# A change to a kernel

A Trainium2 kernel in raw Bass. Each change is traced through the code before it is run; then its result is given, and at the end why.

## The inputs

From the reference program:

~~~python
kernel_name = 'mk_prb_d1_jaxref_r8_7d6433'
~~~

The reference program's inputs, by name, type and shape:

~~~text
L0_attn_x: float32 [8, 512, 128]
L0_attn_W_Q: float32 [128, 128]
L0_attn_W_K: float32 [128, 128]
L0_attn_W_V: float32 [128, 128]
L0_attn_W_O: float32 [128, 128]
L0_ffn_Wg: float32 [8, 128]
L0_ffn_W1: float32 [8, 352, 128]
L0_ffn_W2: float32 [8, 128, 352]
L0_ffn_W3: float32 [8, 352, 128]
~~~

## The kernel

This version passes the check below. Parts that the changes do not touch are left out, as marked.

~~~python
from contextlib import ExitStack
import concourse.bass as bass
# ... lines 3 to 8 stand in the diff
P = 128
B, L, D = 8, 512, 128
H, HD = 16, 8
NT = L // P
TILES = B * NT
E, HID, TOPK = 8, 352, 2
EPS = 1e-5
G = 4
GROUPS = H // G
STEPS = GROUPS * NT
PAIRS = H // 2
TERMS = 6
ROWS = 2 * TERMS * HD
MROWS = 2 * 3
# ... lines 23 to 39 stand in the diff
    for _u in USES:
        if active(_b, _u):
            ORDER[(_b, _u[2], _u[3])] = len(ORDER)
def at(base, slope, d):
    return base + slope * d if not isinstance(d, int) else base + slope * d
def block_kernel(nc, x, w_q, w_k, w_v, w_o, w_g, w1, w2, w3, cos_t, sin_t, out):
    with ExitStack() as ctx:
        def sb(name, shape, dt=F32):
            return ctx.enter_context(nc.sbuf_tensor(name, shape, dt))
        def sem(name):
            return ctx.enter_context(nc.semaphore(name))
        ps = ctx.enter_context(nc.psum_tensor("ps", [P, 8, 512], F32))
        ps_s = ps[:, 0:2, :]
        ps_m = ps[:, 2:6, :]
# ... lines 54 to 61 stand in the diff
        woT = sb("woT", [P, D])
        cos_sb, sin_sb = sb("cos_sb", [P, L]), sb("sin_sb", [P, L])
        ident = sb("ident", [P, P])
        ident_bf = sb("ident_bf", [P, P], BF16)
        w1_sb = sb("w1_sb", [P, E, HID])
        w3_sb = sb("w3_sb", [P, E, HID])
        w2_sb = sb("w2_sb", [P, E, 3, D])
# ... lines 69 to 71 left out
        xn = sb("xn", [P, NT, D])
        xnT = sb("xnT", [P, L])
        v_stage = sb("v_stage", [P, NT, D])
        v_st = [sb(f"v_st{i}", [P, NT, H, 32]) for i in range(2)]
        rope_a, rope_b = sb("rope_a", [P, 2, L]), sb("rope_b", [P, 2, L])
        rest = sb("rest", [P, 2, L])
        parts = sb("parts", [P, 2, 3, L], BF16)
# ... lines 79 to 84 left out
        probs = sb("probs", [P, 8, L])
        ctx_sb = sb("ctx_sb", [P, L])
# ... lines 87 to 102 stand in the diff
        rot_made = sem("rot_made")
        scores_made, probs_made = sem("scores_made"), sem("probs_made")
        pv_done, ctx_copied = sem("pv_done"), sem("ctx_copied")
        max_scores, max_found = sem("max_scores"), sem("max_found")
        max_split, max_rows = sem("max_split"), sem("max_rows")
# ... lines 108 to 119 stand in the diff
        out_dram = out.rearrange("b (t p) d -> b p t d", p=P)
        def wait(eng, semaphore, value):
            if not isinstance(value, int):
                value = eng.to_reg(value)
# ... lines 124 to 133 stand in the diff
            for s in range(5):
                step(0, s, 0)
            with eng.Fori(0, (B - 2) // 2) as it:
                for u in (0, 1):
                    for s in range(5, STEPS):
                        step(u, s, it * 2)
                    for s in range(5):
# ... lines 141 to 150 stand in the diff
            for src, dst in ((w_q, wqT[:]), (w_k, wkT[:]), (w_v, wvg[:, 0:D]), (w_g, wvg[:, D:D + E]), (w_o, woT[:]),
                             (cos_t, cos_sb[:]), (sin_t, sin_sb[:])):
# ... lines 153 to 158 stand in the diff
                sp.dma_start(w2_sb[0:n, :, c, :], w2[h0:h0 + n]).then_inc(ffn_w_loaded, 16)
            def step(b, s, d):
# ... lines 161 to 179 left out
                for u in USES:
                    if u[0] == s and u[2] == "maxT" and active(b, u):
                        grp, n = GROUPS * b + u[3], use_no(b, "maxT", u[3], d)
                        wait(sp, misc_emptied, n + 1)
                        pb = (b + u[3] // GROUPS) % 2
# ... lines 185 to 195 stand in the diff
            pe.wait_ge(consts, 3)
            pe.wait_ge(rot_made, 1)
            def shared(b, u, d):
# ... lines 199 to 219 left out
                                                woT[:], start=True, stop=True)
                elif kind == "xnT":
# ... lines 222 to 227 stand in the diff
                        last = nc.tensor.matmul(ps_misc[:, t * (D + E):(t + 1) * (D + E)],
                                                xnT[:, (t0 + t) * P:(t0 + t + 1) * P], wvg[:], start=True, stop=True)
# ... lines 230 to 233 left out
            def step(b, s, d):
# ... lines 235 to 268 left out
                if 0 <= n < STEPS * B:
# ... lines 270 to 274 left out
                    if pk == 0 and pg == 0:
                        pe.wait_ge(v_placed, at(n // STEPS + 1, 1, d))
                    for j in range(G):
                        last = nc.tensor.matmul(ps_ctx[32 * j:32 * j + 32, :], v_st[pb][:, pk, G * pg + j, :],
                                                probs[:, 4 * (ps_ % 2) + j, :], start=(pk == 0), stop=(pk == NT - 1))
# ... lines 280 to 339 stand in the diff
                kind, rel = u[2], u[3]
                if kind not in ("maxT", "ctxnT", "xnT", "v0", "v1"):
# ... lines 342 to 344 left out
                if kind == "maxT":
                    if GROUPS * b + rel >= 1:
                        act.wait_ge(max_rows, at(32 * (GROUPS * b + rel), 32 * GROUPS, d))
                    nc.scalar.copy(mrow[:], ps_misc.bitcast(BF16)[0:3 * G, 0:L]).then_inc(misc_emptied, 1)
# ... lines 349 to 356 stand in the diff
                    if kind == "v0" and b + rel >= 1:
# ... lines 358 to 365 stand in the diff
                    t0, t1 = (0, NT) if b == -2 else (NT, TILES)
                    act.wait_ge(var_made, b + 3)
                    nc.scalar.activation(root[:, t0:t1], var[:, t0:t1], ACT.Sqrt).then_inc(root_made, 1)
                def exps(j0):
                    for j in (j0, j0 + 1):
                        n = 4 * (STEPS * b + s) + j
                        if j % 4 == 0 and n >= 8:
                            act.wait_ge(pv_done, at(n // 4 - 1, STEPS, d))
                        act.wait_ge(scores_made, at(n + 1, 4 * STEPS, d))
                        nc.scalar.activation(probs[:, n % 8, :], ps_s[:, j % 2, :], ACT.Exp,
                                             scale=float(HD) ** -0.5).then_inc(probs_made, 1)
                if live:
                    exps(0)
                pb, psn = (b, s - 1) if s else (b - 1, STEPS - 1)
                for u in USES:
# ... lines 381 to 428 stand in the diff
            def link(ins, per=None):
                ins.then_inc(dve_seq, 1)
# ... lines 431 to 446 left out
            def statistics(no, t0, t1):
# ... lines 448 to 467 left out
                dve.wait_ge(stat_seq, 3 * no + 3)
            def layer_norm(b, d):
                if b == -2:
                    dve.wait_ge(x_first, 16)
# ... lines 472 to 477 stand in the diff
                                                   mv[:, nt, 0], rstd[:, nt], ALU.subtract, ALU.mult)
                last.then_inc(xn_made, 1)
            def shared(b, u, d):
# ... lines 481 to 485 left out
                if kind == "ctxT":
# ... lines 487 to 490 left out
                    nc.vector.tensor_tensor(
                        ctxn[:, :, g * G * HD:(g + 1) * G * HD].rearrange("p q (j c) -> p q j c", j=G),
                        t4[:, :, :, 0:HD], ctx_r[:].rearrange("p q (j one) -> p q j one", one=1).to_broadcast(
# ... lines 494 to 501 stand in the diff
                    dst = (rope_a if kind in "qk" else rope_b)[:, 0 if kind[0] == "q" else 1, :]
                    nc.vector.tensor_tensor(dst, ps_misc[:], (cos_sb if kind in "qk" else sin_sb)[:],
                                            ALU.mult).then_inc(misc_emptied, 1)
            def step(b, s, d):
                g, kb = s // NT, s % NT
                grp = GROUPS * b + g + 2
                if 0 <= grp < GROUPS * B:
                    if kb == 0 and grp >= 2:
                        dve.wait_ge(max_split, at(grp - 1, GROUPS, d))
                    for half in (0, 1):
                        m = 2 * (NT * grp + kb) + half
                        dve.wait_ge(max_scores, at(m + 1, 2 * STEPS, d))
                        nc.vector.tensor_reduce(negm[:, g % 2, 2 * half:2 * half + 2, kb],
                                                ps_m[:, 2 * half:2 * half + 2, :], axis=AX.X, op=ALU.max,
                                                negate=True).then_inc(max_found, 1)
                if s == 0 and b == -1:
                    dve.wait_ge(x_rest, 16 * (B - 1))
# ... lines 519 to 590 stand in the diff
            def then(ins):
                made[0] += 1
                ins.then_inc(pool_seq, 1)
                pool.wait_ge(pool_seq, made[0])
# ... lines 595 to 598 left out
            for i in (0, 1):
                then(nc.gpsimd.memset(k_st[i][:], 0.0))
                for hh, base, sign in ((0, 2, -1), (1, -3, 1)):
                    v = k_st[i][ROWS:P, hh:H:2, :]
# ... lines 603 to 612 stand in the diff
                for ss in range(STEPS):
                    if ss % NT == 0 and 0 <= GROUPS * bb + ss // NT + 1 < GROUPS * B:
# ... lines 615 to 623 left out
            def step(b, s, d):
# ... lines 625 to 638 left out
                if s == 1 and 0 <= b + 1 < B:
# ... lines 640 to 643 left out
                    for t in range(NT):
                        last = nc.gpsimd.tensor_copy(v_st[(b + 1) % 2][:, t, :, 0:HD],
# ... lines 646 to 653 stand in the diff
                        wait(pool, terms_written, at(2 * TERMS * 16 * (b + 2), 2 * TERMS * 16, d))
                    i = 0
                    for qk, kind in ((0, "qrot"), (1, "krot")):
# ... lines 657 to 663 left out
                        if qk == 0:
# ... lines 665 to 682 stand in the diff
    import concourse.bacc as bacc
# ... lines 684 to 702 left out
~~~

## The check

Each version is built for the chip and then run in the instruction-level simulator with its race detector on. The run must end, and the outputs must be finite and agree with the reference within bounds. A version can fail by a data race, a semaphore race, a deadlock, NaN or inf, wrong values, a read of memory that it has not written, or a refusal by the build. The simulator fills memory that was never written with NaN and refuses most reads of bytes that still belong to an earlier tile. The race detector takes semaphore waits and drains, with what follows from them, as order. Queue order serves between TensorE's matmuls and transposes, except in the row-tile case below; on another engine it does not order a compute instruction's write after an earlier compute instruction's read, whatever the distance. It also counts as data races, when nothing orders them, two engines on one PSUM bank and 32-partition quadrant, reads included; two matmuls from different row tiles of one tiling mode into one bank and quadrant; and two Pool instructions in which different Q7 cores both read or both write the same 16 partitions, the cores being counted from each operand's start partition. A wait on an engine's compute instruction covers its earlier compute instructions. Most reads of SBUF or PSUM bytes last written under another tensor's name are refused, padding included.

## Change 1, to the kernel above

~~~diff
--- before.py
+++ after.py
@@ -3,6 +3,7 @@
 from concourse import mybir
 F32 = mybir.dt.float32
 BF16 = mybir.dt.bfloat16
+I32 = mybir.dt.int32
 ALU = mybir.AluOpType
 ACT = mybir.ActivationFunctionType
 AX = mybir.AxisListType
@@ -23,17 +24,24 @@
 Q_TERMS = [0, 1, 2, 0, 1, 0]
 K_TERMS = [0, 0, 0, 1, 1, 2]
 CH = [(0, 128), (128, 128), (256, 96)]
+XT = (TOPK * TILES * P + E * (P - 1)) // P
+XT += -XT % 4
+ROW = D + 1
 USES = [
     (1, "A", "maxT", 1), (2, "A", "ctxT", -1), (3, "A", "ctxnT", -1), (4, "A", "out", -1),
     (5, "A", "maxT", 2), (6, "A", "ctxT", 0), (7, "A", "xnT", 2),
     (8, "A", "v0", 2), (8, "B", "v1", 2), (9, "A", "maxT", 3), (10, "A", "ctxT", 1), (10, "B", "q", 2),
     (11, "A", "qrot", 2), (11, "B", "k", 2), (12, "A", "krot", 2), (13, "A", "maxT", 4), (14, "A", "ctxT", 2),
 ]
-PREP = ("xnT", "v0", "v1", "q", "qrot", "k", "krot")
+PER_BATCH = len(USES)
+COUNT = (7, "B", "count", 0)
+USES.insert(9, COUNT)
 def active(b, use):
     _, _, kind, rel = use
     if kind in ("maxT", "ctxT"):
         return 0 <= GROUPS * b + rel < GROUPS * B
+    if kind == "count":
+        return b == B - 2
     return 0 <= b + rel < B
 ORDER = {}
 for _b in range(-2, B + 1):
@@ -54,8 +62,8 @@
         ps_ctx = ps[:, 6, :]
         ps_misc = ps[:, 7, :]
         x_sb = sb("x_sb", [P, TILES, D])
-        xnT_all = sb("xnT_all", [P, TILES * P])
-        logits = sb("logits", [P, TILES, E])
+        rows = sb("rows", [P, TILES, ROW])
+        logits = sb("logits", [P, E, TILES])
         wqT, wkT = sb("wqT", [P, D]), sb("wkT", [P, D])
         wqr, wkr = sb("wqr", [P, D]), sb("wkr", [P, D])
         wvg = sb("wvg", [P, D + E])
@@ -87,16 +95,42 @@
         ctx_r = sb("ctx_r", [P, NT, G])
         ctxn = sb("ctxn", [P, NT, D])
         ctxnT = sb("ctxnT", [P, L])
-        r_e = sb("r_e", [P, TILES, E])
-        r_s = sb("r_s", [P, TILES, E])
-        r_rank = sb("r_rank", [P, TILES, E])
-        r_cmp = sb("r_cmp", [P, TILES, E])
-        r_one = sb("r_one", [P, TILES])
-        cw = sb("cw", [P, TILES, E])
-        xcur = [sb(f"xcur{i}", [P, P]) for i in range(2)]
-        gate = [sb(f"gate{i}", [P, HID]) for i in range(2)]
-        hid = [sb(f"hid{i}", [P, HID]) for i in range(2)]
-        hidT = [sb(f"hidT{i}", [P, 3, P]) for i in range(2)]
+        r_e, r_s, r_eq = sb("r_e", [P, E, TILES]), sb("r_s", [P, E, TILES]), sb("r_eq", [P, E, TILES])
+        r_first, r_second = sb("r_first", [P, E, TILES]), sb("r_second", [P, E, TILES])
+        r_top = sb("r_top", [P, 2, TILES])
+        r_at = sb("r_at", [P, TILES])
+        r_sum = sb("r_sum", [P, TILES])
+        r_w = sb("r_w", [P, 2, TILES])
+        r_mask = sb("r_mask", [P, E, TILES], BF16)
+        r_cum = sb("r_cum", [P, E, TILES])
+        r_zero = sb("r_zero", [P, E * TILES])
+        cum_e = sb("cum_e", [P, E + 1])
+        n_e, tl_e, tinc_e, off_e = (sb(n, [P, E]) for n in ("n_e", "tl_e", "tinc_e", "off_e"))
+        r_cmp = sb("r_cmp", [P, E, TILES])
+        ex_cmp = sb("ex_cmp", [1, XT, E - 1])
+        ex_f = sb("ex_f", [1, XT])
+        ex_i = sb("ex_i", [1, XT], I32)
+        slot_f, slot = sb("slot_f", [P, 2, TILES]), sb("slot", [P, 2, TILES], I32)
+        io_i = sb("io_i", [P, XT], I32)
+        io_e = sb("io_e", [P, E])
+        io_n = sb("io_n", [P, TILES])
+        io_x = sb("io_x", [P, XT])
+        dest = sb("dest", [P, TILES], I32)
+        before = sb("before", [P, P], BF16)
+        ones_bf = sb("ones_bf", [P, P], BF16)
+        blank = sb("blank", [P, 8, ROW])
+        xt = [sb(f"xt{i}", [P, ROW]) for i in range(4)]
+        xT = [xn[:, i, :] for i in range(2)]
+        gate = [rest[:].rearrange("p k l -> p (k l)")[:, HID * i:HID * (i + 1)] for i in range(2)]
+        flat = parts[:].rearrange("p k t l -> p (k t l)").bitcast(F32)
+        hid = [flat[:, HID * i:HID * (i + 1)] for i in range(2)]
+        hidT = [flat[:, 2 * HID + 3 * P * i:2 * HID + 3 * P * (i + 1)].rearrange("p (c n) -> p c n", c=3)
+                for i in range(2)]
+        y_sb = [v_stage[:, i, :] for i in range(4)]
+        y_to = [sb(f"y_to{i}", [P, 1], I32) for i in range(4)]
+        y_in = [a[:].rearrange("p k (t d) -> p k t d", t=NT) for a in (rope_a, rope_b)]
+        slots = nc.dram_tensor("slots", (XT * P, ROW), F32).ap()
+        results = nc.dram_tensor("results", (2 * TILES * P + 8 * P, D), F32).ap()
         q_dram = nc.dram_tensor("q_terms", (2, 2, TERMS, HD * H, L), BF16).ap()
         x_first, x_rest, w_loaded, ffn_w_loaded = sem("x_first"), sem("x_rest"), sem("w_loaded"), sem("ffn_w_loaded")
         consts = sem("consts")
@@ -108,12 +142,19 @@
         misc_filled, misc_emptied = sem("misc_filled"), sem("misc_emptied")
         xn_made, v_placed, parts_made = sem("xn_made"), sem("v_placed"), sem("parts_made")
         terms_written, stacks_loaded = sem("terms_written"), sem("stacks_loaded")
-        xnT_kept = sem("xnT_kept")
-        dve_seq, pool_seq, stat_seq = sem("dve_seq"), sem("pool_seq"), sem("stat_seq")
+        rows_kept = sem("rows_kept")
+        dve_seq, pool_seq, stat_seq, r_seq = sem("dve_seq"), sem("pool_seq"), sem("stat_seq"), sem("r_seq")
         var_made, root_made = sem("var_made"), sem("root_made")
-        r_exp, r_shift, cw_made = sem("r_exp"), sem("r_shift"), sem("cw_made")
-        xcur_made, ab_made, gate_made, hid_made = sem("xcur_made"), sem("ab_made"), sem("gate_made"), sem("hid_made")
-        hT_made, hidT_made, y_made, y_added = sem("hT_made"), sem("hidT_made"), sem("y_made"), sem("y_added")
+        blank_made, iotas_made, slots_blank = sem("blank_made"), sem("iotas_made"), sem("slots_blank")
+        r_shift, r_exp, r_chosen, routed = sem("r_shift"), sem("r_exp"), sem("r_chosen"), sem("routed")
+        first_sent, second_sent, dest_moved = sem("first_sent"), sem("second_sent"), sem("dest_moved")
+        xt_loaded = [sem(f"xt_loaded{i}") for i in range(4)]
+        y_sent = [sem(f"y_sent{i}") for i in range(4)]
+        xT_made, xT_copied, up_done = sem("xT_made"), sem("xT_copied"), sem("up_done")
+        gate_made, hid_made = sem("gate_made"), sem("hid_made")
+        hT_made, hidT_copied, y_made, y_copied = sem("hT_made"), sem("hidT_copied"), sem("y_made"), sem("y_copied")
+        y_loaded = [sem(f"y_loaded{i}") for i in range(2)]
+        combined = sem("combined")
         stored = sem("stored")
         block = ctx.enter_context(nc.Block())
         x_dram = x.rearrange("b (t p) d -> b p t d", p=P)
@@ -124,10 +165,10 @@
                 eng.wait_ge(x_first, 16)
             eng.wait_ge(semaphore, value)
         def use_no(b, kind, rel, d):
-            return at(ORDER[(b, kind, rel)], len(USES), d)
+            return at(ORDER[(b, kind, rel)], PER_BATCH, d)
         def uses(b, s, slot):
             return [u for u in USES if u[0] == s and u[1] == slot and active(b, u)]
-        def pipeline(eng, step):
+        def pipeline(eng, step, experts):
             for b in (-2, -1):
                 for s in range(STEPS):
                     step(b, s, 0)
@@ -141,10 +182,20 @@
                         step(u + 1, s, it * 2)
             for s in range(5, STEPS):
                 step(B - 2, s, 0)
-            for s in range(STEPS):
+            for s in range(5):
+                step(B - 1, s, 0)
+            experts()
+            for s in range(5, STEPS):
                 step(B - 1, s, 0)
             for s in range(5):
                 step(B, s, 0)
+        def expert_loop(eng, tile, drain):
+            for j in range(4):
+                tile(j, 0)
+            with eng.Fori(1, XT // 4) as it:
+                for j in range(4):
+                    tile(j, it * 4)
+            drain()
         @block.sync
         def _(sp):
             sp.dma_start(x_sb[:, 0:NT, :], x_dram[0]).then_inc(x_first, 16)
@@ -153,6 +204,10 @@
                 sp.dma_start(dst, src).then_inc(w_loaded, 16)
             for b in range(1, B):
                 sp.dma_start(x_sb[:, NT * b:NT * (b + 1), :], x_dram[b]).then_inc(x_rest, 16)
+            wait(sp, blank_made, 1)
+            for j in range(0, XT, 8):
+                sp.dma_start(slots[j * P:(j + 8) * P].rearrange("(t p) n -> p t n", p=P), blank[:]
+                             ).then_inc(slots_blank, 16)
             sp.dma_start(w1_sb[:], w1).then_inc(ffn_w_loaded, 16)
             sp.dma_start(w3_sb[:], w3).then_inc(ffn_w_loaded, 16)
             for c, (h0, n) in enumerate(CH):
@@ -185,11 +240,36 @@
                         for pr in range(G // 2):
                             sp.dma_start(q_st[pb][ROWS:ROWS + MROWS, 2 * (u[3] % GROUPS) + pr, :],
                                          mrow[MROWS * pr:MROWS * (pr + 1), :]).then_inc(max_rows, 16)
-            pipeline(sp, step)
-            for b in range(B):
-                wait(sp, y_added, E * NT * (b + 1))
-                sp.dma_start(out_dram[b], x_sb[:, NT * b:NT * (b + 1), :]).then_inc(stored, 16)
-            wait(sp, stored, 16 * B)
+                if b == B - 1 and s == 5:
+                    for r in range(4):
+                        wait(sp, y_sent[r], 16 * XT // 4)
+                    load_results(0)
+                    load_results(1)
+                if b == B - 1 and s >= 8:
+                    c = s - 8
+                    wait(sp, combined, c + 1)
+                    if c + 2 < B:
+                        load_results(c + 2)
+                    if c < B - 1:
+                        sp.dma_start(out_dram[c], x_sb[:, NT * c:NT * (c + 1), :]).then_inc(stored, 16)
+            def load_results(c):
+                for k in (0, 1):
+                    src = results[(k * TILES + NT * c) * P:(k * TILES + NT * (c + 1)) * P]
+                    sp.dma_start(y_in[c % 2][:, k], src.rearrange("(t p) d -> p t d", p=P)
+                                 ).then_inc(y_loaded[c % 2], 16)
+            def experts():
+                wait(sp, second_sent, 16 * TILES)
+                def tile(j, d):
+                    if not (isinstance(d, int) and j < 4):
+                        wait(sp, xT_copied, d + (j - 3))
+                    r = j % 4
+                    sp.dma_start(xt[r][:], slots[bass.ds((d + j) * P, P), :]).then_inc(xt_loaded[r], 16)
+                expert_loop(sp, tile, lambda: None)
+            pipeline(sp, step, experts)
+            wait(sp, misc_emptied, len(ORDER))
+            c = B - 1
+            sp.dma_start(out_dram[c], x_sb[:, NT * c:NT * (c + 1), :]).then_inc(stored, 16)
+            sp.wait_ge(stored, 16 * B)
         @block.tensor
         def _(pe):
             pe.wait_ge(w_loaded, 7 * 16)
@@ -222,6 +302,11 @@
                     pe.wait_ge(xn_made, at(b + rel + 1, 1, d))
                     for t in range(NT):
                         last = nc.tensor.transpose(ps_misc[:, t * P:(t + 1) * P], xn[:, t, :], ident[:])
+                elif kind == "count":
+                    pe.wait_ge(r_chosen, 1)
+                    m = r_mask[:].rearrange("p e t -> p (e t)")
+                    nc.tensor.matmul(ps_misc[:, 0:E * TILES], before[:], m, start=True, stop=True)
+                    last = nc.tensor.matmul(ps_misc[:, E * TILES:2 * E * TILES], ones_bf[:], m, start=True, stop=True)
                 elif kind in ("v0", "v1"):
                     t0 = 2 * int(kind[1])
                     for t in (0, 1):
@@ -280,60 +365,69 @@
                     last.then_inc(pv_done, 1)
                 for u in uses(b, s, "B"):
                     shared(b, u, d)
-            pipeline(pe, step)
-            pe.wait_ge(ffn_w_loaded, 5 * 16)
-            pe.wait_ge(misc_emptied, len(ORDER))
-            pe.wait_ge(probs_made, 4 * STEPS * B)
-            pe.wait_ge(max_found, 2 * STEPS * B)
-            pe.wait_ge(ctx_copied, GROUPS * B)
-            def up(n, e, u, d):
-                if e == 0:
-                    pe.wait_ge(xcur_made, n // E + 1 if isinstance(d, int) else d + (u + 1))
-                if not (isinstance(d, int) and n < 2):
-                    pe.wait_ge(hid_made, (n - 1) if isinstance(d, int) else E * d + (E * u + e - 1))
-                for w, k in ((w1_sb, 0), (w3_sb, 1)):
-                    last = nc.tensor.matmul(ps[:, 2 * (e % 2) + k, 0:HID], xcur[u][:], w[:, e, :],
-                                            start=True, stop=True)
-                last.then_inc(ab_made, 1)
-            def down(n):
-                c, d = n
-                e = c % E
-                v = c if d is None else E * d + c
-                pe.wait_ge(hid_made, v + 1)
-                if not (d is None and c < 2):
-                    pe.wait_ge(hidT_made, v - 1)
-                for i, (h0, m) in enumerate(CH):
-                    last = nc.tensor.transpose(ps[0:m, 4 + e % 2, i * P:(i + 1) * P], hid[e % 2][:, h0:h0 + m],
-                                               ident[:])
-                last.then_inc(hT_made, 1)
-            def down2(n):
-                c, d = n
-                e = c % E
-                v = c if d is None else E * d + c
-                pe.wait_ge(hidT_made, v + 1)
-                if not (d is None and c < 2):
-                    pe.wait_ge(y_added, v - 1)
-                for i, (h0, m) in enumerate(CH):
-                    last = nc.tensor.matmul(ps[:, 6 + e % 2, 0:D], hidT[e % 2][0:m, i, :], w2_sb[0:m, e, i, :],
-                                            start=(i == 0), stop=(i == 2))
-                last.then_inc(y_made, 1)
-            def tile(u, d, first):
-                for e in range(E):
-                    c = E * u + e
-                    n = (c, None) if d is None else (c, d)
-                    up(c, e, u % 2, 0 if d is None else d)
-                    if not (first and c < 1):
-                        down((c - 1, d))
-                    if not (first and c < 2):
-                        down2((c - 2, d))
-            tile(0, None, True)
-            tile(1, None, False)
-            with pe.Fori(1, TILES // 2) as it:
-                tile(0, it * 2, False)
-                tile(1, it * 2, False)
-            down((E * TILES - 1, None))
-            down2((E * TILES - 2, None))
-            down2((E * TILES - 1, None))
+            def experts():
+                pe.wait_ge(ffn_w_loaded, 5 * 16)
+                pe.wait_ge(routed, 1)
+                pe.wait_ge(misc_emptied, ORDER[(B - 1, "out", -1)] + 1)
+                pe.wait_ge(probs_made, 4 * (STEPS * (B - 1) + 5))
+                pe.wait_ge(max_found, 2 * (NT * (GROUPS * (B - 1) + 3) + 1))
+                pe.wait_ge(ctx_copied, GROUPS * (B - 1) + 1)
+                def expert_of(j, d):
+                    ap = ex_i[0:1, j:j + 1] if isinstance(d, int) else ex_i[0:1, bass.ds(d + j, 1)]
+                    return pe.value_load(ap, min_val=0, max_val=E - 1)
+                def turn(j, d):
+                    pe.wait_ge(xt_loaded[j % 4], 16 * (j // 4 + 1) if isinstance(d, int) else d * 4 + 16 * (j // 4 + 1))
+                    if not (isinstance(d, int) and j < 1):
+                        pe.wait_ge(xT_copied, d + j)
+                    nc.tensor.transpose(ps[:, 7, 0:P], xt[j % 4][:, 0:D], ident[:]).then_inc(xT_made, 1)
+                def up(j, d):
+                    e = expert_of(j, d)
+                    pe.wait_ge(xT_copied, d + (j + 1))
+                    if not (isinstance(d, int) and j < 2):
+                        pe.wait_ge(hid_made, d + (j - 1))
+                    for k, w in enumerate((w1_sb, w3_sb)):
+                        last = nc.tensor.matmul(ps[:, 2 * (j % 2) + k, 0:HID], xT[j % 2],
+                                                w[:, bass.ds(e, 1), :].rearrange("p a n -> p (a n)"),
+                                                start=True, stop=True)
+                    last.then_inc(up_done, 1)
+                def turn_hidden(j, d):
+                    pe.wait_ge(hid_made, d + (j + 1))
+                    if not (isinstance(d, int) and j < 2):
+                        pe.wait_ge(hidT_copied, 2 * d + 2 * (j - 1))
+                    for i, (h0, m) in enumerate(CH):
+                        last = nc.tensor.transpose(ps[0:m, 4 + j % 2, i * P:(i + 1) * P], hid[j % 2][:, h0:h0 + m],
+                                                   ident[:])
+                    last.then_inc(hT_made, 1)
+                def down(j, d):
+                    e = expert_of(j, d)
+                    pe.wait_ge(hidT_copied, 2 * d + 2 * (j + 1))
+                    if not (isinstance(d, int) and j < 1):
+                        pe.wait_ge(y_copied, d + j)
+                    for i, (h0, m) in enumerate(CH):
+                        last = nc.tensor.matmul(ps[:, 6, 0:D], hidT[j % 2][0:m, i, :],
+                                                w2_sb[0:m, bass.ds(e, 1), i, :].rearrange("p a n -> p (a n)"),
+                                                start=(i == 0), stop=(i == 2))
+                    last.then_inc(y_made, 1)
+                def tile(j, d):
+                    up(j, d)
+                    if not (isinstance(d, int) and j < 2):
+                        down(j - 2, d)
+                    if not (isinstance(d, int) and j + d == XT - 1):
+                        turn(j + 1, d)
+                    if not (isinstance(d, int) and j < 1):
+                        turn_hidden(j - 1, d)
+                turn(0, 0)
+                for j in range(4):
+                    tile(j, 0)
+                with pe.Fori(1, XT // 4 - 1) as it:
+                    for j in range(4):
+                        tile(j, it * 4)
+                for j in range(XT - 4, XT):
+                    tile(j, 0)
+                down(XT - 2, 0)
+                turn_hidden(XT - 1, 0)
+                down(XT - 1, 0)
+            pipeline(pe, step, experts)
         @block.scalar
         def _(act):
             def shared(b, u, d):
@@ -349,8 +443,6 @@
                 elif kind == "ctxnT":
                     nc.scalar.copy(ctxnT[:], ps_misc[:]).then_inc(misc_emptied, 1)
                 elif kind == "xnT":
-                    if b + rel >= 1:
-                        act.wait_ge(xnT_kept, at(b + rel, 1, d))
                     nc.scalar.copy(xnT[:], ps_misc[:]).then_inc(misc_emptied, 1)
                 else:
                     t0 = 2 * int(kind[1])
@@ -358,8 +450,8 @@
                         act.wait_ge(v_placed, at(b + rel, 1, d))
                     both = ps_misc[:, 0:2 * (D + E)].rearrange("p (t n) -> p t n", t=2)
                     nc.scalar.copy(v_stage[:, t0:t0 + 2, :], both[:, :, 0:D])
-                    nc.scalar.copy(logits[:, bass.ds(at(NT * (b + rel) + t0, NT, d), 2), :],
-                                   both[:, :, D:D + E]).then_inc(misc_emptied, 1)
+                    nc.scalar.copy(logits[:, :, bass.ds(at(NT * (b + rel) + t0, NT, d), 2)],
+                                   both[:, :, D:D + E].rearrange("p t e -> p e t")).then_inc(misc_emptied, 1)
             def step(b, s, d):
                 live = 0 <= b < B
                 if b < 0 and s == 0:
@@ -381,48 +473,44 @@
                     if (u[0], u[1]) == (psn, "B") and s and active(b, u):
                         shared(b, u, d)
                 n = STEPS * b + s - 1
-                if n >= NT and n % NT == 0 and n // NT <= GROUPS * B:
-                    grp = n // NT - 1
-                    act.wait_ge(pv_done, at(n, STEPS, d))
-                    if grp >= 1:
-                        key = (grp - 1) - GROUPS * b
-                        act.wait_ge(misc_filled, ctx_use(grp - 1, b, d) + 1)
-                    nc.scalar.copy(ctx_sb[:], ps_ctx[:]).then_inc(ctx_copied, 1)
+                if n >= NT and n % NT == 0 and n // NT <= GROUPS * B and (b, s) != (B - 1, 5):
+                    copy_context(n // NT - 1, b, d)
                 if live:
                     exps(2)
                 for u in uses(b, s, "A"):
                     shared(b, u, d)
+                if (b, s) == (B - 1, 4):
+                    copy_context(GROUPS * b, b, d)
+                if (b, s) == (B - 2, 1):
+                    act.wait_ge(r_shift, 1)
+                    nc.scalar.activation(r_e[:], r_s[:], ACT.Exp).then_inc(r_exp, 1)
+            def copy_context(grp, b, d):
+                act.wait_ge(pv_done, at(NT * (grp + 1), STEPS, d))
+                if grp >= 1:
+                    act.wait_ge(misc_filled, ctx_use(grp - 1, b, d) + 1)
+                nc.scalar.copy(ctx_sb[:], ps_ctx[:]).then_inc(ctx_copied, 1)
             def ctx_use(grp, b, d):
                 for (bb, kind, rel), n in ORDER.items():
                     if kind == "ctxT" and GROUPS * bb + rel == grp:
-                        return at(n, len(USES), d)
-            pipeline(act, step)
-            act.wait_ge(r_shift, 1)
-            nc.scalar.activation(r_e[:], r_s[:], ACT.Exp).then_inc(r_exp, 1)
-            def pair(c, d):
-                e = c % E
-                v = c if d is None else E * d + c
-                act.wait_ge(ab_made, v + 1)
-                if not (d is None and c < 2):
-                    act.wait_ge(hid_made, v - 1)
-                nc.scalar.activation(gate[e % 2][:], ps[:, 2 * (e % 2), 0:HID], ACT.Silu).then_inc(gate_made, 1)
-                if d is None and c < 1:
-                    return
-                back(c - 1, d)
-            def back(c, d):
-                v = c if d is None else E * d + c
-                e = c % E
-                act.wait_ge(hT_made, v + 1)
-                if not (d is None and c < 2):
-                    act.wait_ge(y_made, v - 1)
-                nc.scalar.copy(hidT[e % 2][:, 0:2, :], ps[:, 4 + e % 2, 0:2 * P].rearrange("p (c n) -> p c n", c=2))
-                nc.scalar.copy(hidT[e % 2][0:96, 2, :], ps[0:96, 4 + e % 2, 2 * P:3 * P]).then_inc(hidT_made, 1)
-            for c in range(2 * E):
-                pair(c, None)
-            with act.Fori(1, TILES // 2) as it:
-                for c in range(2 * E):
-                    pair(c, it * 2)
-            back(E * TILES - 1, None)
+                        return at(n, PER_BATCH, d)
+            def experts():
+                def back(j, d):
+                    act.wait_ge(hT_made, d + (j + 1))
+                    if not (isinstance(d, int) and j < 2):
+                        act.wait_ge(y_made, d + (j - 1))
+                    nc.scalar.copy(hidT[j % 2][:, 0:2, :],
+                                   ps[:, 4 + j % 2, 0:2 * P].rearrange("p (c n) -> p c n", c=2))
+                    nc.scalar.copy(hidT[j % 2][0:CH[2][1], 2, :],
+                                   ps[0:CH[2][1], 4 + j % 2, 2 * P:3 * P]).then_inc(hidT_copied, 2)
+                def tile(j, d):
+                    act.wait_ge(up_done, d + (j + 1))
+                    if not (isinstance(d, int) and j < 2):
+                        act.wait_ge(hid_made, d + (j - 1))
+                    nc.scalar.activation(gate[j % 2], ps[:, 2 * (j % 2), 0:HID], ACT.Silu).then_inc(gate_made, 1)
+                    if not (isinstance(d, int) and j < 1):
+                        back(j - 1, d)
+                expert_loop(act, tile, lambda: back(XT - 1, 0))
+            pipeline(act, step, experts)
         @block.vector
         def _(dve):
             count = [0]
@@ -472,6 +560,7 @@
                     statistics(0, 0, NT)
                 if b + 2 >= 1:
                     dve.wait_ge(misc_filled, use_no(b - 1, "xnT", 2, d) + 1)
+                    dve.wait_ge(rows_kept, at(b + 2, 1, d))
                 for t in range(NT):
                     nt = bass.ds(at(NT * (b + 2) + t, NT, d), 1)
                     last = nc.vector.tensor_scalar(xn[:, t, :], x_sb[:, nt, :].rearrange("p a n -> p (a n)"),
@@ -494,8 +583,12 @@
                             [P, NT, G, HD]), ALU.mult).then_inc(misc_emptied, 1)
                 elif kind == "out":
                     sl = x_sb[:, bass.ds(at(NT * (b + rel), NT, d), NT), :]
+                    if b + rel == B - 1:
+                        dve.wait_ge(combined, B)
                     nc.vector.tensor_tensor(sl, ps_misc.rearrange("p (t n) -> p t n", t=NT), sl,
                                             ALU.add).then_inc(misc_emptied, 1)
+                elif kind == "count":
+                    place()
                 else:
                     if kind == "q" and b + rel >= 1:
                         dve.wait_ge(parts_made, at(b + rel, 1, d))
@@ -519,72 +612,134 @@
                     statistics(1, NT, TILES)
                 if s == 5 and 0 <= b + 2 < B:
                     layer_norm(b, d)
-                for slot in "AB":
-                    for u in uses(b, s, slot):
+                if b == B - 2 and s == 0:
+                    shift_logits()
+                if b == B - 2 and s == 2:
+                    scores()
+                if b == B - 2 and s in (3, 4):
+                    choose(s - 3)
+                for slot_ in "AB":
+                    for u in uses(b, s, slot_):
                         shared(b, u, d)
-            pipeline(dve, step)
-            chain = [tot]
+                if b == B - 2 and s == 8:
+                    place_rows()
+                if b == B - 1 and s >= 8:
+                    combine(s - 8)
+            chain = [0]
             def then(ins):
                 chain[0] += 1
-                ins.then_inc(dve_seq, 1)
-                dve.wait_ge(dve_seq, chain[0])
-            def over(a, n=E):
-                return a.rearrange("p (t one) -> p t one", one=1).to_broadcast([P, TILES, n])
-            dve.wait_ge(misc_emptied, len(ORDER))
-            then(nc.vector.tensor_reduce(r_one[:], logits[:], axis=AX.X, op=ALU.max))
-            nc.vector.tensor_tensor(r_s[:], logits[:], over(r_one[:]), ALU.subtract).then_inc(r_shift, 1)
-            dve.wait_ge(r_exp, 1)
-            then(nc.vector.tensor_reduce(r_one[:], r_e[:], axis=AX.X, op=ALU.add))
-            then(nc.vector.reciprocal(r_one[:], r_one[:]))
-            then(nc.vector.tensor_tensor(r_s[:], r_e[:], over(r_one[:]), ALU.mult))
-            then(nc.vector.memset(r_rank[:], 0.0))
-            for j in range(E):
-                col = r_s[:, :, j:j + 1]
-                if j + 1 < E:
-                    nc.vector.tensor_tensor(r_cmp[:, :, j + 1:E], col.to_broadcast([P, TILES, E - j - 1]),
-                                            r_s[:, :, j + 1:E], ALU.is_ge)
-                then(nc.vector.tensor_tensor(r_cmp[:, :, 0:j + 1], col.to_broadcast([P, TILES, j + 1]),
-                                             r_s[:, :, 0:j + 1], ALU.is_gt))
-                then(nc.vector.tensor_tensor(r_rank[:], r_rank[:], r_cmp[:], ALU.add))
-            then(nc.vector.tensor_scalar(r_cmp[:], r_rank[:], float(TOPK), None, ALU.is_lt))
-            then(nc.vector.tensor_tensor(r_cmp[:], r_cmp[:], r_s[:], ALU.mult))
-            then(nc.vector.tensor_reduce(r_one[:], r_cmp[:], axis=AX.X, op=ALU.add))
-            then(nc.vector.tensor_scalar(r_one[:], r_one[:], 1e-20, None, ALU.add))
-            then(nc.vector.reciprocal(r_one[:], r_one[:]))
-            then(nc.vector.tensor_tensor(cw[:], r_cmp[:], over(r_one[:]), ALU.mult))
-            def pair(c, d, t_reg, t_off):
-                e = c % E
-                v = c if d is None else E * d + c
-                dve.wait_ge(gate_made, v + 1)
-                if not (d is None and c < 2):
-                    dve.wait_ge(hT_made, v - 1)
-                nc.vector.tensor_tensor(hid[e % 2][:], gate[e % 2][:], ps[:, 2 * (e % 2) + 1, 0:HID],
-                                        ALU.mult).then_inc(hid_made, 1)
-                if d is None and c < 2:
-                    return
-                add(c - 2, d)
-            def add(c, d):
-                e = c % E
-                v = c if d is None else E * d + c
-                dve.wait_ge(y_made, v + 1)
-                if not (d is None and c == 0):
-                    dve.wait_ge(y_added, v)
-                if d is None:
-                    t = c // E
-                    xs, w = x_sb[:, t, :], cw[:, t, e:e + 1]
+                ins.then_inc(r_seq, 1)
+                dve.wait_ge(r_seq, chain[0])
+            def by_tile(a):
+                return a.rearrange("p e t -> p t e")
+            def over_e(a, n=E):
+                return a.rearrange("p (one t) -> p one t", one=1).to_broadcast([P, n, TILES])
+            def over_t(a):
+                return a.rearrange("p (e one) -> p e one", one=1).to_broadcast([P, E, TILES])
+            def shift_logits():
+                dve.wait_ge(misc_emptied, ORDER[(B - 3, "v1", 2)] + 1)
+                then(nc.vector.tensor_reduce(r_sum[:], by_tile(logits[:]), axis=AX.X, op=ALU.max))
+                nc.vector.tensor_tensor(r_s[:], logits[:], over_e(r_sum[:]), ALU.subtract).then_inc(r_shift, 1)
+            def scores():
+                dve.wait_ge(r_exp, 1)
+                then(nc.vector.tensor_reduce(r_sum[:], by_tile(r_e[:]), axis=AX.X, op=ALU.add))
+                then(nc.vector.reciprocal(r_sum[:], r_sum[:]))
+                then(nc.vector.tensor_tensor(r_s[:], r_e[:], over_e(r_sum[:]), ALU.mult))
+            def choose(k):
+                if k == 0:
+                    dve.wait_ge(iotas_made, 1)
+                one_hot = (r_first, r_second)[k]
+                then(nc.vector.tensor_reduce(r_top[:, k, :], by_tile(r_s[:]), axis=AX.X, op=ALU.max))
+                then(nc.vector.tensor_tensor(r_eq[:], r_s[:], over_e(r_top[:, k, :]), ALU.is_equal))
+                then(nc.vector.tensor_tensor(r_eq[:], r_eq[:], over_t(io_e[:]), ALU.mult))
+                then(nc.vector.tensor_reduce(r_at[:], by_tile(r_eq[:]), axis=AX.X, op=ALU.min))
+                then(nc.vector.tensor_tensor(one_hot[:], over_t(io_e[:]), over_e(r_at[:]), ALU.is_equal))
+                if k == 0:
+                    then(nc.vector.scalar_tensor_tensor(r_s[:], r_first[:], -4.0, r_s[:], op0=ALU.mult, op1=ALU.add))
                 else:
-                    t = d + c // E if c >= 0 else d - 1
-                    xs = x_sb[:, bass.ds(t, 1), :].rearrange("p a n -> p (a n)")
-                    w = cw[:, bass.ds(t, 1), e:e + 1].rearrange("p a n -> p (a n)")
-                nc.vector.scalar_tensor_tensor(xs, ps[:, 6 + e % 2, 0:D], w, xs,
-                                               op0=ALU.mult, op1=ALU.add).then_inc(y_added, 1)
-            for c in range(2 * E):
-                pair(c, None, None, None)
-            with dve.Fori(1, TILES // 2) as it:
-                for c in range(2 * E):
-                    pair(c, it * 2, None, None)
-            add(E * TILES - 2, None)
-            add(E * TILES - 1, None)
+                    nc.vector.tensor_tensor(r_mask[:], r_first[:], r_second[:], ALU.add).then_inc(r_chosen, 1)
+            def place():
+                total = ps_misc[:, E * TILES:2 * E * TILES]
+                flat = r_cum[:].rearrange("p e t -> p (e t)")
+                then(nc.vector.tensor_tensor_scan(flat, total, r_zero[:], 0.0, ALU.add, ALU.add))
+                then(nc.vector.tensor_copy(cum_e[:, 1:E + 1], r_cum[:, :, TILES - 1]))
+                then(nc.vector.tensor_tensor(flat, flat, total, ALU.subtract))
+                nc.vector.tensor_tensor(flat, flat, ps_misc[:, 0:E * TILES], ALU.add).then_inc(misc_emptied, 1)
+            def place_rows():
+                then(nc.vector.tensor_tensor(n_e[:], cum_e[:, 1:E + 1], cum_e[:, 0:E], ALU.subtract))
+                then(nc.vector.tensor_tensor(r_cmp[:], over_t(n_e[:]), over_e(io_n[:]), ALU.is_gt))
+                then(nc.vector.tensor_reduce(tl_e[:], r_cmp[:], axis=AX.X, op=ALU.add))
+                then(nc.vector.tensor_tensor_scan(tinc_e[:], tl_e[:], r_zero[:, 0:E], 0.0, ALU.add, ALU.add))
+                then(nc.vector.tensor_tensor(off_e[:], tinc_e[:], tl_e[:], ALU.subtract))
+                then(nc.vector.scalar_tensor_tensor(off_e[:], off_e[:], float(P), cum_e[:, 0:E], op0=ALU.mult,
+                                                    op1=ALU.subtract))
+                dve.wait_ge(misc_emptied, ORDER[(B - 2, "count", 0)] + 1)
+                then(nc.vector.tensor_tensor(r_cum[:], r_cum[:], over_t(off_e[:]), ALU.add))
+                for k, one_hot in ((0, r_first), (1, r_second)):
+                    then(nc.vector.tensor_tensor(r_cmp[:], one_hot[:], r_cum[:], ALU.mult))
+                    then(nc.vector.tensor_reduce(slot_f[:, k, :], by_tile(r_cmp[:]), axis=AX.X, op=ALU.add))
+                then(nc.vector.tensor_copy(slot[:], slot_f[:]))
+                then(nc.vector.tensor_tensor(
+                    ex_cmp[:], io_x[0:1, :].rearrange("p (x one) -> p x one", one=1).to_broadcast([1, XT, E - 1]),
+                    tinc_e[0:1, 0:E - 1].rearrange("p (one e) -> p one e", one=1).to_broadcast([1, XT, E - 1]),
+                    ALU.is_ge))
+                then(nc.vector.tensor_reduce(ex_f[:], ex_cmp[:], axis=AX.X, op=ALU.add))
+                nc.vector.tensor_copy(ex_i[:], ex_f[:]).then_inc(routed, 1)
+                then(nc.vector.tensor_tensor(r_sum[:], r_top[:, 0, :], r_top[:, 1, :], ALU.add))
+                then(nc.vector.tensor_scalar(r_sum[:], r_sum[:], 1e-20, None, ALU.add))
+                then(nc.vector.reciprocal(r_sum[:], r_sum[:]))
+                for k in (0, 1):
+                    then(nc.vector.tensor_tensor(r_w[:, k, :], r_top[:, k, :], r_sum[:], ALU.mult))
+            def combine(c):
+                dve.wait_ge(y_loaded[c % 2], 32 * (c // 2 + 1))
+                dve.wait_ge(misc_emptied, ORDER[(B - 1, "out", -1)] + 1)
+                for k in (0, 1):
+                    for t in range(NT):
+                        sl = x_sb[:, NT * c + t, :]
+                        last = nc.vector.scalar_tensor_tensor(sl, y_in[c % 2][:, k, t, :],
+                                                              r_w[:, k, NT * c + t:NT * c + t + 1], sl,
+                                                              op0=ALU.mult, op1=ALU.add)
+                    if k == 0:
+                        then(last)
+                last.then_inc(combined, 1)
+            def experts():
+                def copy_xT(j, d):
+                    dve.wait_ge(xT_made, d + (j + 1))
+                    if not (isinstance(d, int) and j < 4):
+                        dve.wait_ge(y_sent[j % 4], d * 4 + 16 * (j // 4))
+                    nc.vector.tensor_copy(y_to[j % 4][:], xt[j % 4][:, D:D + 1].bitcast(I32))
+                    if not (isinstance(d, int) and j < 2):
+                        dve.wait_ge(up_done, d + (j - 1))
+                    nc.vector.tensor_copy(xT[j % 2], ps[:, 7, 0:P]).then_inc(xT_copied, 1)
+                def copy_y(j, d):
+                    dve.wait_ge(y_made, d + (j + 1))
+                    if not (isinstance(d, int) and j < 4):
+                        dve.wait_ge(y_sent[j % 4], d * 4 + 16 * (j // 4))
+                    nc.vector.tensor_copy(y_sb[j % 4], ps[:, 6, 0:D]).then_inc(y_copied, 1)
+                def tile(j, d):
+                    if not (isinstance(d, int) and j < 2):
+                        copy_y(j - 2, d)
+                    if not (isinstance(d, int) and j + d == XT - 1):
+                        copy_xT(j + 1, d)
+                    dve.wait_ge(gate_made, d + (j + 1))
+                    if not (isinstance(d, int) and j < 2):
+                        dve.wait_ge(hT_made, d + (j - 1))
+                    nc.vector.tensor_tensor(hid[j % 2], gate[j % 2], ps[:, 2 * (j % 2) + 1, 0:HID],
+                                            ALU.mult).then_inc(hid_made, 1)
+                copy_xT(0, 0)
+                for j in range(4):
+                    tile(j, 0)
+                with dve.Fori(1, XT // 4 - 1) as it:
+                    for j in range(4):
+                        tile(j, it * 4)
+                for j in range(XT - 4, XT):
+                    tile(j, 0)
+                copy_y(XT - 2, 0)
+                copy_y(XT - 1, 0)
+            nc.vector.memset(r_zero[:], 0.0)
+            nc.vector.memset(ones_bf[:], 1.0)
+            then(nc.vector.memset(cum_e[:, 0:1], 0.0))
+            pipeline(dve, step, experts)
         @block.gpsimd
         def _(pool):
             made = [0]
@@ -603,10 +758,24 @@
                     then(nc.gpsimd.memset(v, 1.0))
                     then(nc.gpsimd.affine_select(out=v, in_=v, compare_op=ALU.is_ge, fill=0.0, base=base,
                                                  pattern=[[0, PAIRS], [0, L]], channel_multiplier=sign))
+            then(nc.gpsimd.memset(before[:], 1.0))
+            then(nc.gpsimd.affine_select(out=before[:], in_=before[:], compare_op=ALU.is_gt, fill=0.0, base=0,
+                                         pattern=[[1, P]], channel_multiplier=-1))
             pool.wait_ge(consts, 2)
             for i in (0, 1):
                 last = nc.gpsimd.memset(v_st[i][:, :, :, HD:HD + 1], 1.0)
             last.then_inc(consts, 1)
+            for n, base, step_, mult, dst in ((E, -E, 1, 0, io_e), (TILES, 0, P, 0, io_n), (XT, 0, 1, 0, io_x)):
+                then(nc.gpsimd.iota(io_i[:, 0:n], pattern=[[step_, n]], base=base, channel_multiplier=mult))
+                then(nc.gpsimd.tensor_copy(dst[:], io_i[:, 0:n]))
+            then(nc.gpsimd.iota(dest[:], pattern=[[P, TILES]], base=0, channel_multiplier=1))
+            then(nc.gpsimd.tensor_copy(rows[:, :, D].bitcast(I32), dest[:]))
+            then(nc.gpsimd.memset(blank[:], 0.0))
+            then(nc.gpsimd.iota(blank[:, :, D].bitcast(I32), pattern=[[P, 8]], base=2 * TILES * P,
+                                channel_multiplier=1))
+            nc.gpsimd.memset(io_i[:], 0).then_inc(iotas_made, 1)
+            pool.wait_ge(iotas_made, 1)
+            nc.gpsimd.tensor_copy(io_i[:], io_i[:]).then_inc(blank_made, 1)
             M_LINKS, S_LINKS = 3, 5
             seq_at, tot = {}, made[0]
             for bb in range(-2, B + 1):
@@ -646,8 +815,11 @@
                                                      v_stage[:, t, :].rearrange("p (h c) -> p h c", h=H))
                     last.then_inc(v_placed, 1)
                 if s == 8 and 0 <= b + 2 < B:
-                    wait(pool, misc_emptied, use_no(b, "xnT", 2, d) + 1)
-                    nc.gpsimd.tensor_copy(xnT_all[:, bass.ds(at(L * (b + 2), L, d), L)], xnT[:]).then_inc(xnT_kept, 1)
+                    wait(pool, xn_made, at(b + 3, 1, d))
+                    nc.gpsimd.tensor_copy(rows[:, bass.ds(at(NT * (b + 2), NT, d), NT), 0:D],
+                                          xn[:]).then_inc(rows_kept, 1)
+                if (b == B - 2 and s >= 9) or (b == B - 1 and s <= 4):
+                    send(s - 9 if b == B - 2 else s + 7)
                 if s == 12 and 0 <= b + 2 < B:
                     base = seq_at[("s", b)]
                     if b + 2 >= 1:
@@ -665,18 +837,30 @@
                             link(last, base, i + 5, d)
                         i += 5
                     last.then_inc(parts_made, 1)
-            pipeline(pool, step)
-            wait(pool, xnT_kept, B)
-            def stage(u, d):
-                if d is not None:
-                    wait(pool, ab_made, E * (d - 1 + u))
-                src = xnT_all[:, bass.ds((u if d is None else d + u) * P, P)]
-                nc.gpsimd.tensor_copy(xcur[u][:], src).then_inc(xcur_made, 1)
-            stage(0, None)
-            stage(1, None)
-            with pool.Fori(1, TILES // 2) as it:
-                stage(0, it * 2)
-                stage(1, it * 2)
+            def send(i):
+                per = -(-2 * TILES // 12)
+                for n in range(i * per, min((i + 1) * per, 2 * TILES)):
+                    k, t = n // TILES, n % TILES
+                    if n == 0:
+                        pool.wait_ge(routed, 1)
+                        pool.wait_ge(slots_blank, 16 * (XT // 8))
+                        pool.wait_ge(rows_kept, B)
+                    if n == TILES:
+                        pool.wait_ge(first_sent, 16 * TILES)
+                        nc.gpsimd.iota(rows[:, :, D].bitcast(I32), pattern=[[P, TILES]], base=TILES * P,
+                                       channel_multiplier=1).then_inc(dest_moved, 1)
+                        pool.wait_ge(dest_moved, 1)
+                    nc.gpsimd.indirect_dma_start(
+                        out=slots, out_offset=bass.IndirectOffsetOnAxis(ap=slot[:, k, t:t + 1], axis=0),
+                        in_=rows[:, t, :], in_offset=None).then_inc((first_sent, second_sent)[k], 16)
+            def experts():
+                def tile(j, d):
+                    wait(pool, y_copied, d + (j + 1))
+                    nc.gpsimd.indirect_dma_start(
+                        out=results, out_offset=bass.IndirectOffsetOnAxis(ap=y_to[j % 4][:], axis=0),
+                        in_=y_sb[j % 4], in_offset=None).then_inc(y_sent[j % 4], 16)
+                expert_loop(pool, tile, lambda: None)
+            pipeline(pool, step, experts)
 INS = ["x", "w_q", "w_k", "w_v", "w_o", "w_g", "w1", "w2", "w3", "cos_t", "sin_t"]
 def kernel(L0_attn_x, L0_attn_W_Q, L0_attn_W_K, L0_attn_W_V, L0_attn_W_O, L0_ffn_Wg, L0_ffn_W1, L0_ffn_W2, L0_ffn_W3):
     import numpy as np
~~~

### Trace

1. The diff, hunk by hunk.
- Constants: I32, XT, ROW = 129 and PER_BATCH are added; COUNT is inserted into USES at index 9; `active` makes it live only at b == B-2.
- Buffers: xnT_all becomes rows; logits becomes [P, E, TILES]; routing, iota, xt, blank and y_to tiles are new; gate, hid, hidT, xT, y_sb and y_in are views of phase-one buffers; slots and results are new in DRAM.
- Semaphores: rows_kept replaces xnT_kept; r_seq, r_chosen, routed, sent, xt, y and combined semaphores are added.
- pipeline: takes `experts`, called between steps 4 and 5 of B-1; expert_loop is new.
- sync: blanks slots, loads tiles and results, stores per batch.
- tensor: "count" matmuls into bank 7; experts indexed by value_load.
- scalar: xnT wait removed, logits layout changed, context copy moved at B-1, router Exp at `(b, s) == (B - 2, 1)`.
- vector: a rows_kept wait, router pieces at `b == B - 2` with s of 0, 2, 3, 4 and 8, combine at B-1, and new experts.
- gpsimd: iotas, blank rows, rows copy, sends, result scatter.

2. Sizes. TILES = 32. XT = (2*32*128 + 8*127)//128 = 9208//128 = 71, and `XT += -XT % 4` makes 72. `range(0, XT, 8)` gives 9 blanks that end exactly at row block 72, and `16 * (XT // 8)` = 144 matches. Count output is 256 + 256 = 512 fp32, exactly bank 7. The parts view holds 3072 bf16 = 1536 fp32; hid and hidT take 704 + 768 = 1472. rest holds 1024 fp32 against 704 for gate. All fit.

3. Space. About 31 KB leaves (xnT_all 16384 bytes, five 1024-byte router tiles, gate, hid, hidT and xcur), and about 35 KB arrives (rows 16512, blank 4128, xt 2064, ex_cmp 2016 and the small tiles). Growth is a few KB. The full total cannot be formed because allocations are left out.

4. Does COUNT upset the order of bank 7 uses? It stands after v1 in the list although its step is 7 and v0/v1 are at step 8. At b = 6 the entries xnT, v0 and v1 have b + 2 = 8 and are inactive, so count follows ctxT (step 5) and precedes maxT (step 9). The ORDER dictionary and the emission agree. Loop uses have bases b = 0 to 2 and slope 17 = PER_BATCH; the insertion affects only numbers from count onward, all of which are emitted statically.

5. Is xn safe under the Pool copy into rows? Pool waits `xn_made` >= b+3 and increments rows_kept; before rewriting xn, DVE waits `rows_kept` >= b+2. For b = -1, the batch 1 norm waits for 1, which is batch 0's copy. The last column of rows comes from an earlier Pool instruction that Pool waits on. Closed.

6. Removal of `act.wait_ge(xnT_kept, ...)`. Pool no longer reads xnT. PE is the remaining reader visible here, and ACT's copy of a new xnT follows a misc_filled signal from a later PE instruction than those reads. The wait is not needed.

7. Startup. blank_made is incremented by a Pool copy issued after waits on its predecessors, so SP's blank DMAs read finished bytes. The DVE memsets of r_zero and ones_bf precede a `then` memset whose wait covers them. The iotas start at partition 0, so each Q7 core stays on its own partitions.

8. Where are the router pieces emitted? Conditions such as `if b == B - 2 and s == 0:` are Python tests made while the program is built, on the b passed to `step`. With B = 8 they need b = 6. The calls made by pipeline are:
- `for b in (-2, -1)`: b = -2, -1, all s.
- `for s in range(5): step(0, s, 0)`: b = 0.
- `with eng.Fori(0, (B - 2) // 2) as it:` body: `step(u, s, it * 2)` with u = 0, 1 and s = 5..15, then `step(u + 1, s, it * 2)` with b = 1, 2 and s = 0..4.
- `for s in range(5, STEPS): step(B - 2, s, 0)`: b = 6, s = 5..15.
- b = 7: s = 0..4, experts, s = 5..15; then b = 8, s = 0..4.

9. Run the loop by hand. At it = 0, u = 0 the second inner loop performs batch 1's steps 0..4; u = 1 performs batch 2's. At it = 1 they are batches 3 and 4. At it = 2, u = 0 gives batch 5 and u = 1 gives batch 2 + 4 = 6. Thus steps 0..4 of batch 6 run only in the loop body, traced as b = 2 with d = `it * 2`. The test sees 2 == 6, which is false. The body is emitted once and cannot carry a batch-6 case.

10. What is missing, then? On DVE, `shift_logits()` (s == 0), `scores()` (s == 2) and `choose(s - 3)` (s in 3, 4) are never emitted. On ACT, `if (b, s) == (B - 2, 1):` is never true, so the Exp and its r_exp increment do not exist either. ACT is not stuck on r_shift because its wait is missing as well.

11. Do any other lines supply the signals? `r_chosen` is incremented only at `nc.vector.tensor_tensor(r_mask[:], ...).then_inc(r_chosen, 1)` inside `choose(1)`. In the router hunks `choose` is called only from the step test above. The left-out lines belong to the version before, which had no r_chosen.

12. Who waits? `count` is (7, "B") and active at b == 6, a step that is emitted statically. PE there executes `pe.wait_ge(r_chosen, 1)` before the two matmuls. The value is 0 and stays 0. PE stops at batch 6, step 7.

13. Follow the others. DVE's `place()` consumes PE's count result, and `place_rows()` at b = 6, s = 8 waits `misc_emptied` past count, which only `place()` would raise. So `routed` is never incremented, and Pool's `send(0)` at s = 9 stops at `pool.wait_ge(routed, 1)`. ACT runs out of scores_made, and SP waits in experts for `second_sent`. Nothing frees PE.

14. Could a read of unwritten r_mask, r_s or ex_i come first? r_mask is read only by the count matmuls behind PE's wait; r_first, r_top and ex_i are read after count has completed. None is reached, so no NaN or unwritten read precedes the stop.

15. Build hazards, briefly. Count's operands are both bf16, with an fp32 output in PSUM; Pool's new instructions touch only SBUF and DRAM; the ACT logits copy writes SBUF; the two inputs of each new DVE operation in this phase start at partition 0. Acceptance of `value_load` and the scan form by the builder is not settled by the printed lines, and the Trainium skill does not say.

16. The expert phase, briefly. copy_y reuses `y_sb[j % 4]` behind y_sent of four tiles back, and turn waits xT_copied before rewriting bank 7. These run after the stop and cannot affect the first failure.

17. Weighing. The one certain fault is the unsatisfiable `r_chosen` wait: the router's first four stages are keyed to steps of batch B-2 that exist only inside the runtime loop. It holds on every schedule, and no race was found ahead of it. The remaining risk to this forecast is a builder refusal of a new operand form. The expected failure is a hang with PE waiting for r_chosen to reach 1.

Verdict before the run: it deadlocks (chance of passing: 3 in 100).

### Result

The version deadlocked.

~~~text
DeadlockException: Deadlock detected!
simulate(): machine quiescent with 17 timeline(s) still parked — deadlock:
  The program has branches, so an instruction said to be still to come may never run.
  Core 0: PE is stuck at I-1933 (Ma
~~~

## Trying a fix

Steps 8 to 12 found this fault: batch `B - 2` has no static steps 0 to 4, so `r_chosen` stays 0. The message parks 17 timelines with PE at I-1933; its cut at "(Ma" hides the awaited semaphore. The router must run in static steps 5 and 6.

~~~diff
--- before.py
+++ after.py
@@ -428,4 +428,5 @@
                 turn_hidden(XT - 1, 0)
                 down(XT - 1, 0)
+                pe.wait_ge(y_copied, XT)
             pipeline(pe, step, experts)
         @block.scalar
@@ -482,5 +483,5 @@
                 if (b, s) == (B - 1, 4):
                     copy_context(GROUPS * b, b, d)
-                if (b, s) == (B - 2, 1):
+                if (b, s) == (B - 2, 5):
                     act.wait_ge(r_shift, 1)
                     nc.scalar.activation(r_e[:], r_s[:], ACT.Exp).then_inc(r_exp, 1)
@@ -613,10 +614,10 @@
                 if s == 5 and 0 <= b + 2 < B:
                     layer_norm(b, d)
-                if b == B - 2 and s == 0:
+                if b == B - 2 and s == 5:
                     shift_logits()
-                if b == B - 2 and s == 2:
+                if b == B - 2 and s == 6:
                     scores()
-                if b == B - 2 and s in (3, 4):
-                    choose(s - 3)
+                    choose(0)
+                    choose(1)
                 for slot_ in "AB":
                     for u in uses(b, s, slot_):
~~~

DVE shifts at step 5, ACT exponentiates there, and DVE chooses at step 6, before `count` at step 7. No awaited event lies later in the queues. The added `y_copied` wait guards a likely second fault: after `experts`, PE returns to bank 6 while DVE may still read the last tile. Sizes are unchanged and the waits form no cycle. The main risk is the expert phase, which has never run: indirect DMAs, dynamic indices and views of older buffers. Chance of passing: 66 in 100.

The patched version passed the check.

The run confirms that the one-off router work, once emitted in static steps, frees `count` and all that follows; the patched version was not run on a chip. The patch cures the hang. The cause's "must run in static steps 5 and 6" is too strong: taking the last pass of the `Fori` out as static steps should do too. The router's spread over more steps is given up. The `y_copied` wait guesses at left-out lines; untested alone, it may be surplus order.

## Why change 1 failed

The rule comes from the code. A test such as `if b == B - 2 and s == 0:` is decided while the program is built, on the `b` passed to `step`, and inside `Fori` that `b` is only a base. Before the change the router stood after `pipeline(dve, step)` and `pipeline(act, step)`, under no test on the batch, so it was always emitted.

A chip would hang too. The Trainium skill's page "Debugging Trainium Hangs" names an unsatisfiable semaphore wait as a cause of hangs.

On a chip. The chip was not run.

The trace in hindsight. The forecast was right. Steps 8 to 12 decided it.

- Step 3: "about 35 KB arrives". The printed new tiles sum to 36,836 bytes per partition before padding, against 31,360 leaving.
- Step 4: "count follows ctxT (step 5)". That use is `(6, "A", "ctxT", 0)`, so step 6; step 5 holds maxT.
- Step 13: "SP waits in experts for `second_sent`". SP never gets there: at batch 6, step 9, the active maxT use makes it wait on `misc_emptied`, which stops rising at count.

Step 6 leaned on a misc_filled wait of ACT that is left out. The runs settle step 15's doubt: the build took `value_load` and the scan. The patched version's pass also carries the expert phase of step 16, which the first run never reached.

To carry over. When one-off work is attached to a schedule step by a Python test on the batch number, list the literal values that each unrolled call and each `Fori` body passes, and confirm that the step is emitted outside the loop, before trusting any wait on that work.
